# Two attention passes followed by a routed top-two expert feed-forward

A Trainium2 kernel in raw Bass, and a series of changes to it. Each change is traced through the code, then its result is given.

Per image the kernel normalises, runs two attention passes on the tensor engine with high and low operand parts, and stores token rows in `acc_d` and `xf_d`. `route` then fills `expert_of`, `fresh`, `gather_at`, `scatter_at` and `slot_w`, and a loop runs over `STEPS` expert steps of 256 slots each, with weights and tokens held in two halves chosen by the step's parity. In each step SP loads weights, Pool gathers rows and scatter-adds results into `acc_d`, Act and Vector and Pool split weights into high and low parts, and PE computes both products. Where `fresh` is 0 the half already holds the right expert, so the engines skip the weight load and the splits and advance the counters instead. Semaphores with fixed counts per step (8 on `ws_act`, 4 on `ws_dve` and `ws_pool`, 32 on `added`) order the engines.

## The inputs

The reference program's inputs, by name, type and shape:

~~~text
x: float32 [4, 256, 32, 32]
L0_conv_gn_weight: float32 [256]
L0_conv_gn_bias: float32 [256]
L0_conv_qkv_w: float32 [768, 256]
L0_conv_qkv_b: float32 [768]
L0_conv_out_w: float32 [256, 256]
L0_conv_out_b: float32 [256]
L1_attn_qW1: float32 [256, 256]
L1_attn_qW2: float32 [256, 256]
L1_attn_kW1: float32 [256, 256]
L1_attn_kW2: float32 [256, 256]
L1_attn_vW1: float32 [256, 256]
L1_attn_vW2: float32 [256, 256]
L1_attn_aWq: float32 [256, 256]
L1_attn_aWk: float32 [256, 256]
L1_attn_aWv: float32 [256, 256]
L1_attn_Wout: float32 [256, 256]
L1_ffn_gate_w: float32 [256, 8]
L1_ffn_w1: float32 [8, 256, 1024]
L1_ffn_b1: float32 [8, 1024]
L1_ffn_w2: float32 [8, 1024, 256]
L1_ffn_b2: float32 [8, 256]
L1_ffn_ln_g: float32 [256]
L1_ffn_ln_b: float32 [256]
~~~

## The kernel

This version passes the check below. Parts that the changes do not touch are left out, as marked.

~~~python
from contextlib import ExitStack
import concourse.bass as bass
from concourse import mybir
P = 128
ALU = mybir.AluOpType
ACT = mybir.ActivationFunctionType
AXX = mybir.AxisListType.X
F32 = mybir.dt.float32
F32R = mybir.dt.float32r
I32 = mybir.dt.int32
PASSES = ((0, 0), (0, 1), (1, 0))
WQ, WK, Q1, K1, V1, AQ, AK, VO, QA, KA, VA, VB = range(12)
DIRECT = 7
def at(turn, per_turn, n):
    return turn * per_turn + n
def hybrid_block_kernel(nc, x, qT, kT, v_w, oT, qk_b, v_b, out_b, gn, W1, W2T, a_qk, a_vT, Wout,
                        gate_w, w1, b1, w2, b2, ln_g, ln_b, out):
    B, C, T = x.shape
    KC = C // P
    NT = T // P
    HALF = 512
    NH = T // HALF
    TOK = B * T
    TILES = TOK // P
    E = gate_w.shape[1]
    FF = w1.shape[2]
    FC = FF // P
    GROUP = C // 32
    STEP = 256
    SUB = STEP // P
    STEPS = TOK * 2 // STEP + E
    COLS = STEPS * SUB
    GN_EPS = LN_EPS = 1e-5
    SKIP = 2 * TOK
# ... lines 35 to 37 left out
    acc_d = nc.dram_tensor("acc_rows", (TOK, C), F32, kind="Internal").ap()
    xf_d = nc.dram_tensor("xf_rows", (TOK, C), F32, kind="Internal").ap()
# ... lines 40 to 44 left out
    with ctx:
        def psum(name, cols):
            return ctx.enter_context(nc.psum_tensor(name, [P, cols], F32))
        def sem(name):
            return ctx.enter_context(nc.semaphore(name))
        def sb(name, shape, dt=F32, scope=ctx):
            return scope.enter_context(nc.sbuf_tensor(name, shape, dt))
        ps = psum("ps", 8 * 512)
        def bank(n, cols=512, count=1):
            return ps[:, n * 512:(n - 1 + count) * 512 + cols]
# ... lines 55 to 63 left out
        def bs(name, shape, dt=F32):
            return sb(name, shape, dt, batch_scope)
# ... lines 66 to 121 left out
        def rs(name, shape, dt=F32):
            return sb(name, shape, dt, route_scope)
        expert_of = ctx.enter_context(nc.sbuf_tensor("expert_of", [P, STEPS], I32))
        fresh = ctx.enter_context(nc.sbuf_tensor("fresh", [P, STEPS], I32))
# ... lines 126 to 164 left out
        def es(name, shape, dt=F32):
            return sb(name, shape, dt, ex_scope)
# ... lines 167 to 184 left out
        S = {}
        def signal(name):
            S[name] = sem(name)
            return S[name]
# ... lines 189 to 252 left out
        b_in = [signal(f"b_in{n}") for n in range(2)]
        ws_act = signal("ws_act")
        ws_dve = signal("ws_dve")
        ws_pool = signal("ws_pool")
        g_in = [signal(f"g_in{n}") for n in range(2)]
        idx_g = signal("idx_g")
        idx_s = signal("idx_s")
        xt_mm = signal("xt_mm")
        xt_hi = signal("xt_hi")
        xt_lo = signal("xt_lo")
        h_mm = signal("h_mm")
        h_act = signal("h_act")
        h_hi = signal("h_hi")
        h_lo = signal("h_lo")
        y_mm = signal("y_mm")
        y_dve = signal("y_dve")
        y_act = signal("y_act")
        added = signal("added")
        y_free = signal("y_free")
        r_in = [signal(f"r_in{n}") for n in range(2)]
        o_mm = signal("o_mm")
        o_act = signal("o_act")
        o_dve = signal("o_dve")
        o_out = [signal(f"o_out{n}") for n in range(2)]
        R = [("u", 0, 0, 0), ("u", 0, 0, 1), ("u", 1, 0, 0), ("u", 1, 0, 1),
             ("u", 0, 1, 0), ("u", 0, 1, 1), ("u", 1, 1, 0), ("u", 1, 1, 1)]
        R += [("p", 0, n, m) for n in range(NH) for m in range(KC)]
        R += [("u", 2, n, m) for n in range(NH) for m in range(KC)]
        R += [("p", 1, n, m) for n in range(NH) for m in range(KC)]
        R += [("v", 2, j, 0) for j in range(NT // 2)]
        RG = len(R)
        R_DVE = [sum(k != "v" for k, *_ in R[:g + 1]) for g in range(RG)]
        RD = R_DVE[-1]
        R_BANKS = (4, 5, 6, 7)
        block = ctx.enter_context(nc.Block())
        POWS = 1 + NT + 2
        PJ = 12
        def ends(eng, b, semaphores):
            for s in semaphores:
                eng.wait_ge(s, at(b, 1, 1))
        RAW_IN = 14 * 16
        ROW_IN = 9 * 16
        @block.sync
        def _(sp):
# ... lines 297 to 311 left out
            sp.sem_inc(sp_end, 1)
            def image(b, last):
                sp.wait_ge(r_ready, at(b, 1, 1))
                sp.sem_inc(sp_held, 1)
                sp.dma_start(acc_t[:, bass.ds(b * NT, NT), :], tok[:, :, :]).then_inc(stored, 16)
                sp.wait_ge(xf_ready, at(b, 1, 1))
                sp.sem_inc(sp_held, 1)
                sp.dma_start(xf_t[:, bass.ds(b * NT, NT), :], xf[:, :, :]).then_inc(stored, 16)
                if not last:
                    sp.dma_start(xn[:, :, :], x_d[b + 1] if isinstance(b, int) else
                                 x_d[bass.ds(b + 1, 1)].rearrange("b p k t -> (b p) k t")
                                 ).then_inc(x_in, 16)
                sp.wait_ge(stored, at(b, 32, 32))
                sp.sem_inc(sp_end, 1)
            with sp.Fori(0, B - 1) as b:
                image(b, False)
            image(B - 1, True)
            sp.wait_ge(tables, 4)
            ends(sp, B, (pe_end, act_end, dve_end, pool_end))
            def expert_load(s, n, u, first):
                if not first:
                    sp.wait_ge(ws_act, at(s, 8, -8))
                    sp.sem_inc(sp_held, 1)
                    sp.wait_ge(ws_dve, at(s, 4, -4))
                    sp.sem_inc(sp_held, 1)
                    sp.wait_ge(ws_pool, at(s, 4, -4))
                    sp.sem_inc(sp_held, 1)
                e = sp.value_load(expert_of[0:1, bass.ds(s, 1)], min_val=0, max_val=E - 1)
                def weights():
                    sp.dma_start(w1r[:, n, :].rearrange("p (k f) -> p k f", k=KC),
                                 w1_d[bass.ds(e, 1)].rearrange("e p k f -> (e p) k f")).then_inc(w1_in[n], 16)
                    sp.dma_start(w2r[:, n, :].rearrange("p (f c) -> p f c", f=FC),
                                 w2_d[bass.ds(e, 1)].rearrange("e p f c -> (e p) f c")).then_inc(w2_in[n], 16)
                if first:
                    weights()
                else:
                    with sp.If(sp.value_load(fresh[0:1, bass.ds(s, 1)], min_val=0, max_val=1) == 1):
                        weights()
                    with sp.Else():
                        sp.wait_ge(w1_in[n], at(u, 16, 0))
                        sp.sem_inc(w1_in[n], 16)
                        sp.wait_ge(w2_in[n], at(u, 16, 0))
                        sp.sem_inc(w2_in[n], 16)
                if not first:
                    sp.wait_ge(h_act, at(s, FC, -FC))
                    sp.sem_inc(sp_held, 1)
                    sp.wait_ge(y_dve, at(s, 1, -1))
                    sp.sem_inc(sp_held, 1)
                sp.dma_start(b1t[:, n, :], b1[bass.ds(e, 1)].rearrange("e p f -> (e p) f")
                             ).then_inc(b_in[n], 16)
                sp.dma_start(b2t[:, n, :], b2[bass.ds(e, 1), :].to_broadcast((P, C))).then_inc(b_in[n], 16)
            expert_load(0, 0, 0, True)
            expert_load(1, 1, 0, True)
            with sp.Fori(1, STEPS // 2) as i:
                for n in range(2):
                    expert_load(i * 2 + n, n, i, False)
            sp.wait_ge(added, STEPS * SUB * 16)
            ends(sp, B + 1, (pe_end, act_end, dve_end))
            G = TILES // 4
            for g in range(2):
                sp.dma_start(rows[:, g % 2, :, :], acc_t[:, 4 * g:4 * g + 4, :]).then_inc(r_in[g % 2], 16)
            def piece(g, n, more):
                sp.wait_ge(o_act, at(g, 1, 1))
                sp.wait_ge(o_dve, at(g, 1, 1))
                b = g // NH
                sp.dma_start(out_d[b, :, :, n * HALF:(n + 1) * HALF],
                             cols_out[:, n, :, :]).then_inc(o_out[n], 16)
                if more:
                    sp.dma_start(rows[:, n, :, :], acc_t[:, bass.ds((g + 2) * 4, 4), :]).then_inc(r_in[n], 16)
            for g in range(G):
                piece(g, g % 2, g + 2 < G)
# ... lines 383 to 385 left out
        def _(pool):
            g = nc.gpsimd
            made = [0]
            def make(ins):
                made[0] += 1
                ins.then_inc(c_made, 1)
# ... lines 392 to 395 left out
            make(g.iota(iota_i[:, :], pattern=[[1, P]], base=0, channel_multiplier=0))
            pool.wait_ge(c_made, made[0])
            make(g.affine_select(out=ident[:, :], in_=ident[:, :], compare_op=ALU.not_equal, fill=1.0,
                                 base=0, pattern=[[-1, P]], channel_multiplier=1))
# ... lines 400 to 402 left out
            make(g.affine_select(out=wide, in_=wide, compare_op=ALU.is_ge, fill=0.0,
                                 base=0, pattern=[[-GROUP, P // GROUP], [0, GROUP]], channel_multiplier=1))
            pool.wait_ge(c_made, made[0])
            make(g.affine_select(out=wide, in_=wide, compare_op=ALU.is_ge, fill=0.0, base=GROUP - 1,
                                 pattern=[[GROUP, P // GROUP], [0, GROUP]], channel_multiplier=-1))
# ... lines 408 to 410 left out
            def rsqrt(b, n, dst, src):
                pool.wait_ge(pow_in, at(b, POWS, n + 1))
                g.tensor_tensor(dst, src, minus_half[:, 0:src.shape[1]], ALU.pow).then_inc(pow_out, 1)
            with pool.Fori(0, B) as b:
                rsqrt(b, 0, gn_r[:, :], gn_var[:, :])
                for i in range(NT):
                    rsqrt(b, 1 + i, ln_r[:, i:i + 1], ln_eps[:, i:i + 1])
                for i in range(2):
                    rsqrt(b, 1 + NT + i, ln_r[:, :], ln_eps[:, :])
                pool.sem_inc(pool_end, 1)
            ends(pool, B, (pe_end, act_end, dve_end, sp_end))
            g.iota(number_i[:, :], pattern=[[P, TILES]], base=1, channel_multiplier=1).then_inc(num_done, 1)
            pool.wait_ge(num_done, 1)
            g.tensor_copy(number[:, :], number_i[:, :]).then_inc(num_done, 1)
            pool.wait_ge(tables, 4)
            def gather(s, n, first):
                if not first:
                    pool.wait_ge(xt_mm, at(s, 1, -1))
                    pool.sem_inc(pool_held, 1)
                g.tensor_copy(now_g[:, n, :], gather_at[:, bass.ds(s * SUB, SUB)]).then_inc(idx_g, 1)
                pool.wait_ge(idx_g, at(s, 1, 1))
                pool.sem_inc(pool_held, 1)
                for h in range(SUB):
                    g.indirect_dma_start(out=xg[:, n, h, :], out_offset=None, in_=xf_d,
                                         in_offset=bass.IndirectOffsetOnAxis(ap=now_g[:, n, h:h + 1], axis=0),
                                         bounds_check=TOK - 1, oob_is_err=True).then_inc(g_in[n], 16)
            def scatter(s, n, first):
                g.tensor_copy(now_s[:, n, :], scatter_at[:, bass.ds(s * SUB, SUB)]).then_inc(idx_s, 1)
                pool.wait_ge(idx_s, at(s, 1, 1))
                pool.wait_ge(y_act, at(s, 1, 1))
                if not first:
                    pool.wait_ge(added, at(s, SUB * 16, 0))
                pool.sem_inc(y_free, 1)
                for h in range(SUB):
                    g.indirect_dma_start(out=acc_d, out_offset=bass.IndirectOffsetOnAxis(
                        ap=now_s[:, n, h:h + 1], axis=0), in_=y_w[:, n, h, :], in_offset=None,
                        bounds_check=TOK - 1, oob_is_err=False, compute_op=ALU.add).then_inc(added, 16)
            def lo_pieces(s, n, u):
                if isinstance(s, int) and s < 2:
                    split_w2(s, n, u)
                    return
                with pool.If(pool.value_load(fresh[0:1, bass.ds(s, 1)], min_val=0, max_val=1) == 1):
                    split_w2(s, n, u)
                with pool.Else():
                    pool.wait_ge(ws_pool, at(s, 4, 0))
                    pool.sem_inc(ws_pool, 4)
            def split_w2(s, n, u):
                pool.wait_ge(w2_in[n], at(u, 16, 16))
                if not (isinstance(s, int) and s < 2):
                    pool.wait_ge(y_mm, at(s, FC, -FC))
                for f in range(4, 8):
                    pool.wait_ge(ws_act, at(s, 8, f + 1))
                    c = slice((2 * (f - 4)) * C, (2 * (f - 4) + 2) * C)
                    g.tensor_tensor(w2s[n][1][:, :, :].rearrange("p f c -> p (f c)")[:, c], w2r[:, n, c],
                                    w2s[n][0][:, :, :].rearrange("p f c -> p (f c)")[:, c].bitcast(F32),
                                    ALU.subtract).then_inc(ws_pool, 1)
            gather(0, 0, True)
            gather(1, 1, True)
            lo_pieces(0, 0, 0)
            def steps(i, first, last):
                for n in range(2):
                    s = i * 2 + n
                    if not last:
                        gather(s + 2, n, False)
                    if not (first and n == 0):
                        scatter(s - 1, 1 - n, first)
                    if not (last and n == 1):
                        lo_pieces(s + 1, 1 - n, (i if n == 0 else i + 1))
# ... lines 479 to 484 left out
        def _(act):
            a = nc.scalar
            act.wait_ge(w_in, RAW_IN + ROW_IN - 16)
            flat_h = wh[:, :, :, :].rearrange("p w k c -> p w (k c)")
            a.mul(raw[:, 0, :], raw[:, 0, :], C ** -0.5).then_inc(w_hi, 1)
            a.mul(qk_bias[:, 0:KC], qk_bias[:, 0:KC], C ** -0.5).then_inc(w_hi, 1)
            act.wait_ge(w_hi, 1)
            a.copy(flat_h[:, 0:DIRECT, :], raw[:, 0:DIRECT, :]).then_inc(w_hi, 1)
            for n, w in enumerate((VO, QA, KA, VA)):
                act.wait_ge(w_fold, n + 1)
                if w == VA:
                    a.copy(raw_vo[:, :], bank(n)).then_inc(vo_ready, 1)
                a.copy(flat_h[:, w, :], bank(n)).then_inc(w_hi, 1)
            act.wait_ge(w_fold, 5)
            a.copy(flat_h[:, VB, :], bank(4)).then_inc(w_hi, 1)
            act.sem_inc(act_end, 1)
            def image(b):
                def w(s, per, n):
                    act.wait_ge(s, at(b, per, n))
                ends(act, b, (pe_end, dve_end, sp_end))
                for k in range(KC):
# ... lines 506 to 518 left out
                def exp1(i):
                    w(s_max, NT, i + 1)
                    if i >= 2:
                        w(pt_mm, NT, i - 1)
                    a.activation(prob[:, i % 2, :], bank(2 * (i % 2), count=2), ACT.Exp,
                                 bias=neg_max[:, i:i + 1], accum_out=row_sum[:, i:i + 1]).then_inc(p_exp, 1)
                def hi1(i):
                    w(pt_mm, NT, i + 1)
                    if i >= 1:
                        w(av_mm, NT, i)
                    a.copy(pr[0][:, 0, :], bank(4, count=2)).then_inc(pt_hi, 1)
                def hi_tn(h):
                    w(tn_mm, 2, h + 1)
                    a.copy(xs[0][:, :, h * HALF:(h + 1) * HALF],
                           bank(2 * h, count=2).rearrange("p (k t) -> p k t", k=KC)).then_inc(tn_hi, 1)
# ... lines 534 to 557 left out
                def exp2(i):
                    w(s2_max, NT, i + 1)
                    if i >= 2:
                        w(p2_lo, NT, i - 1)
                    a.activation(prob[:, i % 2, :], bank(2 * (i % 2), count=2), ACT.Exp,
                                 bias=neg_max[:, i:i + 1], accum_out=row_sum[:, i:i + 1]).then_inc(p2_exp, 1)
                def hi2(i):
                    w(p2_exp, NT, i + 1)
                    if i >= 2:
                        w(av2_mm, NT, i - 1)
                    a.copy(pr[0][:, i % 2, :], prob[:, i % 2, :]).then_inc(p2_hi, 1)
# ... lines 569 to 576 left out
            with act.Fori(0, B) as b:
                image(b)
            act.wait_ge(top_done, 2)
            a.activation(exps[:, :, :], scratch[:, :, :], ACT.Exp).then_inc(exp_done, 1)
            act.wait_ge(tables, 4)
            def w_piece(s, n, u, f):
                first = isinstance(s, int) and s < 2
                if f < 4:
                    if f == 0:
                        act.wait_ge(w1_in[n], at(u, 16, 16))
                        if not first:
                            act.wait_ge(h_mm, at(s, FC, -FC))
                    dst = w1s[n][0][:, :, :].rearrange("p k f -> p (k f)")
                    src = w1r
                else:
                    if f == 4:
                        act.wait_ge(w2_in[n], at(u, 16, 16))
                        if not first:
                            act.wait_ge(y_mm, at(s, FC, -FC))
                    dst = w2s[n][0][:, :, :].rearrange("p f c -> p (f c)")
                    src = w2r
                c = slice((f % 4) * 512, (f % 4 + 1) * 512)
                a.copy(dst[:, c], src[:, n, c]).then_inc(ws_act, 1)
            def x_hi(s, n):
                act.wait_ge(xt_mm, at(s, 1, 1))
                a.copy(xt[n][0][:, :, :].rearrange("p k t -> p (k t)"), bank(6)).then_inc(xt_hi, 1)
            for f in range(8):
                w_piece(0, 0, 0, f)
            x_hi(0, 0)
            def steps(i, first, last):
                for n in range(2):
                    s = i * 2 + n
                    act.wait_ge(b_in[n], at(i, 32, 32))
                    if last and n == 1:
                        chunks(i, n, first, last, False)
                    elif first and n == 0:
                        chunks(i, n, first, last, True)
                    else:
                        with act.If(act.value_load(fresh[0:1, bass.ds(s + 1, 1)], min_val=0, max_val=1) == 1):
                            chunks(i, n, first, last, True)
                        with act.Else():
                            act.wait_ge(ws_act, at(s, 8, 8))
                            act.sem_inc(ws_act, 8)
                            chunks(i, n, first, last, False)
            def chunks(i, n, first, last, split):
                if True:
                    s = i * 2 + n
                    for f in range(FC):
                        gi = n * FC + f
                        act.wait_ge(h_mm, at(i, 2 * FC, gi + 1))
                        if not (first and gi < 4):
                            act.wait_ge(h_lo, at(i, 2 * FC, gi - 3))
                        a.activation(h32[:, gi % 4, :], bank(gi % 4, STEP), ACT.Gelu,
                                     bias=b1t[:, n, f:f + 1]).then_inc(h_act, 1)
                        if split:
                            w_piece(s + 1, 1 - n, (i if n == 0 else i + 1), f)
                        if f == 4 and not (last and n == 1):
                            x_hi(s + 1, 1 - n)
                        if f == 3 and not (first and n == 0):
                            y_scale(s - 1, 1 - n, first)
            def y_scale(s, n, first):
                act.wait_ge(y_dve, at(s, 1, 1))
                if not first:
                    act.wait_ge(y_free, at(s, 1, 0))
                for h in range(SUB):
                    ins = a.activation(y_w[:, n, h, :], y_b[:, h, :], ACT.Copy,
                                       scale=slot_w[:, bass.ds(s * SUB + h, 1)])
                ins.then_inc(y_act, 1)
            steps(0, True, False)
            with act.Fori(1, STEPS // 2 - 1) as i:
                steps(i, False, False)
            steps(STEPS // 2 - 1, False, True)
            y_scale(STEPS - 1, 1, False)
            act.sem_inc(act_end, 1)
            for gi in range(TILES // 4):
                act.wait_ge(o_mm, gi + 1)
                if gi >= 2:
                    act.wait_ge(o_out[gi % 2], gi // 2 * 16)
                a.copy(cols_out[:, gi % 2, 0, :], bank(2 * (gi % 2))).then_inc(o_act, 1)
        def route(dve, v):
            done = [0]
            def step(ins):
                done[0] += 1
                ins.then_inc(own_r, 1)
            def settle():
                dve.wait_ge(own_r, done[0])
            def wide(a):
                return a.unsqueeze(2).to_broadcast((P, TILES, E))
# ... lines 665 to 725 left out
            settle()
            v.tensor_scalar(expert_of[:, :], expert_f[:, :], float(E - 1), None, ALU.min).then_inc(tables, 1)
            dve.wait_ge(tables, 1)
            v.tensor_tensor(fresh[:, 2:STEPS], expert_of[:, 2:STEPS], expert_of[:, 0:STEPS - 2],
                            ALU.not_equal).then_inc(tables, 1)
            rank = bank(0, TILES * E).rearrange("p (t e) -> p t e", e=E)
            step(v.tensor_tensor(slot_all[:, :, :], rank, prefix[src][:, :, :], ALU.add))
# ... lines 733 to 759 left out
            dve.wait_ge(pick_mm, 2 * TILES)
            v.tensor_copy(slot_w[:, :], bank(2)[:, COLS:2 * COLS]).then_inc(tables, 1)
            step(v.tensor_scalar(at_f[:, :], bank(2)[:, 0:COLS], -1.0, None, ALU.add))
            settle()
            step(v.tensor_scalar(gather_at[:, :], at_f[:, :], 0.0, None, ALU.max))
            step(v.tensor_scalar(at_m[:, :], at_f[:, :], 0.0, float(SKIP), ALU.is_lt, ALU.mult))
            settle()
            v.tensor_tensor(scatter_at[:, :], at_f[:, :], at_m[:, :], ALU.add).then_inc(tables, 1)
        @block.vector
        def _(dve):
# ... lines 770 to 772 left out
            def step(ins):
                count[0] += 1
                ins.then_inc(own, 1)
            def settle():
                dve.wait_ge(own, count[0] if turn[0] is None else at(turn[0], OWN_B, OWN_P + count[0]))
            def settle_aggr():
                settle()
                v.memset(spare[:, :], 0.0)
# ... lines 781 to 800 left out
            def image(b):
                turn[0] = b
                def w(s, per, n):
                    dve.wait_ge(s, at(b, per, n))
# ... lines 805 to 852 left out
                def max1(i):
                    w(s_mm, NT, i + 1)
                    v.tensor_reduce(neg_max[:, i:i + 1], bank(2 * (i % 2), count=2), AXX, ALU.max,
                                    negate=True).then_inc(s_max, 1)
                def lo1(i):
                    w(pt_mm, NT, i + 1)
                    step(v.tensor_tensor(x_row[:, i % 2, :], bank(6 + i % 2)[:, C:2 * C], o_row[:, :], ALU.add))
                    step(v.reciprocal(row_inv[:, i:i + 1], row_sum[:, i:i + 1]))
                    w(pt_hi, NT, i + 1)
                    v.tensor_tensor(pr[1][:, 0, :], bank(4, count=2), pr[0][:, 0, :].bitcast(F32),
                                    ALU.subtract).then_inc(pt_lo, 1)
                def out1(i):
                    w(av_mm, NT, i + 1)
                    settle()
                    v.scalar_tensor_tensor(tok[:, i, :], bank(6 + i % 2)[:, 0:C], row_inv[:, i:i + 1],
                                           x_row[:, i % 2, :], ALU.mult, ALU.add).then_inc(t_done, 1)
                    w(t_done, NT, i + 1)
                    step(v.bn_stats(ln_bn[:, i, :], tok[:, i, :]))
                    settle_aggr()
                    step(v.bn_aggr(ln_mv[:, i, :], ln_bn[:, i, :]))
                    settle()
                    v.tensor_scalar(ln_eps[:, i:i + 1], ln_mv[:, i, 1:2], LN_EPS, None,
                                    ALU.add).then_inc(pow_in, 1)
                def norm1(i):
                    w(pow_out, POWS, i + 2)
                    v.tensor_scalar(tn[:, i, :], tok[:, i, :], ln_mv[:, i, 0:1], ln_r[:, i:i + 1],
                                    ALU.subtract, ALU.mult).then_inc(tn_tok, 1)
                def lo_tn(h):
                    w(tn_hi, 2, h + 1)
                    c = slice(h * HALF, (h + 1) * HALF)
                    v.tensor_tensor(xs[1][:, :, c], bank(2 * h, count=2).rearrange("p (k t) -> p k t", k=KC),
                                    xs[0][:, :, c].bitcast(F32), ALU.subtract).then_inc(tn_lo, 1)
# ... lines 885 to 916 left out
                def max2(i):
                    w(s2_mm, NT, i + 1)
                    v.tensor_reduce(neg_max[:, i:i + 1], bank(2 * (i % 2), count=2), AXX, ALU.max,
                                    negate=True).then_inc(s2_max, 1)
                def lo2(i):
                    w(p2_hi, NT, i + 1)
                    if i >= 2:
                        w(av2_mm, NT, i - 1)
                    v.tensor_tensor(pr[1][:, i % 2, :], prob[:, i % 2, :], pr[0][:, i % 2, :].bitcast(F32),
                                    ALU.subtract).then_inc(p2_lo, 1)
                def values2(i):
                    w(p2_exp, NT, i + 1)
                    if i >= 2:
                        w(av2_mm, NT, i - 1)
                    step(v.reciprocal(row_inv[:, i:i + 1], row_sum[:, i:i + 1]))
                    settle()
                    step(v.tensor_scalar(vk[0][:, i % 2, :], v32[:, i, :], row_inv[:, i:i + 1], None, ALU.mult))
                    settle()
                    v.scalar_tensor_tensor(vk[1][:, i % 2, :], v32[:, i, :], row_inv[:, i:i + 1],
                                           vk[0][:, i % 2, :].bitcast(F32), ALU.mult,
                                           ALU.subtract).then_inc(v2_done, 1)
# ... lines 938 to 981 left out
            route(dve, v)
            def w_piece(s, n, u, f):
                first = isinstance(s, int) and s < 2
                if f == 0:
                    dve.wait_ge(w1_in[n], at(u, 16, 16))
                    if not first:
                        dve.wait_ge(h_mm, at(s, FC, -FC))
                dve.wait_ge(ws_act, at(s, 8, f + 1))
                c = slice(f * 512, (f + 1) * 512)
                v.tensor_tensor(w1s[n][1][:, :, :].rearrange("p k f -> p (k f)")[:, c], w1r[:, n, c],
                                w1s[n][0][:, :, :].rearrange("p k f -> p (k f)")[:, c].bitcast(F32),
                                ALU.subtract).then_inc(ws_dve, 1)
            def x_lo(s, n):
                dve.wait_ge(xt_hi, at(s, 1, 1))
                v.tensor_tensor(xt[n][1][:, :, :].rearrange("p k t -> p (k t)"), bank(6),
                                xt[n][0][:, :, :].rearrange("p k t -> p (k t)").bitcast(F32),
                                ALU.subtract).then_inc(xt_lo, 1)
            def y_bias(s, n, first):
                dve.wait_ge(y_mm, at(s, FC, FC))
                if not first:
                    dve.wait_ge(y_act, at(s, 1, 0))
                ins = v.tensor_tensor(y_b[:, :, :], bank(4 + n).rearrange("p (h c) -> p h c", h=SUB),
                                      b2t[:, n:n + 1, :].to_broadcast((P, SUB, C)), ALU.add)
                ins.then_inc(y_dve, 1)
            for f in range(4):
                w_piece(0, 0, 0, f)
            x_lo(0, 0)
            def steps(i, first, last):
                for n in range(2):
                    s = i * 2 + n
                    if last and n == 1:
                        chunks(i, n, first, last, False)
                    elif first and n == 0:
                        chunks(i, n, first, last, True)
                    else:
                        with dve.If(dve.value_load(fresh[0:1, bass.ds(s + 1, 1)], min_val=0, max_val=1) == 1):
                            chunks(i, n, first, last, True)
                        with dve.Else():
                            dve.wait_ge(ws_dve, at(s, 4, 4))
                            dve.sem_inc(ws_dve, 4)
                            chunks(i, n, first, last, False)
            def chunks(i, n, first, last, split):
                if True:
                    s = i * 2 + n
                    for f in range(FC):
                        gi = n * FC + f
                        dve.wait_ge(h_act, at(i, 2 * FC, gi + 1))
                        if not (first and n == 0):
                            dve.wait_ge(y_mm, at(i, 2 * FC, gi + 1 - FC))
                        v.tensor_copy(hs[0][:, f, :], h32[:, gi % 4, :]).then_inc(h_hi, 1)
                        dve.wait_ge(h_hi, at(i, 2 * FC, gi + 1))
                        v.tensor_tensor(hs[1][:, f, :], h32[:, gi % 4, :], hs[0][:, f, :].bitcast(F32),
                                        ALU.subtract).then_inc(h_lo, 1)
                        if f == 2 and not (first and n == 0):
                            y_bias(s - 1, 1 - n, first)
                        if split and f < 4:
                            w_piece(s + 1, 1 - n, (i if n == 0 else i + 1), f)
                        if f == 4 and not (last and n == 1):
                            x_lo(s + 1, 1 - n)
            steps(0, True, False)
            with dve.Fori(1, STEPS // 2 - 1) as i:
                steps(i, False, False)
            steps(STEPS // 2 - 1, False, True)
            y_bias(STEPS - 1, 1, False)
            dve.sem_inc(dve_end, 1)
            for gi in range(TILES // 4):
                dve.wait_ge(o_mm, gi + 1)
                if gi >= 2:
# ... lines 1050 to 1052 left out
        def _(pe):
            t = nc.tensor
            def three(out, left, right, first=True, last=True, **more):
                for n, (l, r) in enumerate(PASSES):
                    ins = t.matmul(out, left[l], right[r], start=first and n == 0, stop=last and n == 2, **more)
                return ins
            def weight(slot, k, m):
                return [w[:, slot, k, m * P:(m + 1) * P] for w in (wh, wl)]
            def weight_row(slot, k):
                return [w[:, slot, k, :] for w in (wh, wl)]
            def fold(n, left, right):
                for m in range(KC):
                    for k in range(KC):
                        ins = t.matmul(bank(n)[:, m * C:(m + 1) * C], left[:, k * C + m * P:k * C + (m + 1) * P],
                                       right[:, k * C:(k + 1) * C], start=(k == 0), stop=(k == KC - 1))
                ins.then_inc(w_fold, 1)
            pe.wait_ge(w_in, RAW_IN + ROW_IN - 16)
            fold(0, raw[:, 7, :], raw[:, 8, :])
            fold(1, raw[:, 9, :], raw[:, 5, :])
            fold(2, raw[:, 10, :], raw[:, 6, :])
            fold(3, raw[:, 12, :], raw[:, 13, :])
            pe.wait_ge(vo_ready, 1)
            fold(4, raw[:, 11, :], raw_vo[:, :])
            pe.wait_ge(vb_ready, KC)
            for k in range(KC):
                ins = t.matmul(bank(5, C), vb_wide[:, k, :], raw[:, 8, k * C:(k + 1) * C],
                               start=(k == 0), stop=(k == KC - 1))
            ins.then_inc(w_fold, 1)
            pe.wait_ge(c_made, CONSTANTS)
            pe.wait_ge(w_lo, 6)
            pe.sem_inc(pe_end, 1)
            def image(b):
                def w(s, per, n):
                    pe.wait_ge(s, at(b, per, n))
                ends(pe, b, (act_end, dve_end))
                w(gn_stat, 2, 1)
                t.matmul(bank(7)[:, 0:2 * KC], same_group[:, :], gn_mv[:, :, :].rearrange("p k s -> p (k s)"),
                         start=True, stop=True).then_inc(gn_mm, 1)
                w(gn_stat, 2, 2)
                t.matmul(bank(7)[:, 8:8 + KC], same_group[:, :], gn_d2[:, :],
                         start=True, stop=True).then_inc(gn_mm, 1)
                w(xn_lo, KC, KC)
                for gi in range(PJ):
# ... lines 1096 to 1111 left out
                def scores(i, rows_of, cols_of, signal_):
                    for n in range(NH):
                        for k in range(KC):
                            ins = three(bank(2 * (i % 2) + n), [a[:, k, i * P:(i + 1) * P] for a in rows_of],
                                        [a[:, k, n * HALF:(n + 1) * HALF] for a in cols_of], k == 0, k == KC - 1)
                    ins.then_inc(signal_, 1)
# ... lines 1118 to 1130 left out
                def mix1(i):
                    w(pt_lo, NT, i + 1)
                    for j in range(NT):
                        ins = three(bank(6 + i % 2)[:, 0:C], [a[:, 0, j * P:(j + 1) * P] for a in pr],
                                    [a[:, j, :] for a in vs], j == 0, j == NT - 1)
                    ins.then_inc(av_mm, 1)
                def turn_tn(h):
                    w(tn_tok, NT, 4 * h + 4)
                    for k in range(KC):
                        for j in range(4):
                            ins = t.transpose(bank(2 * h + k)[:, j * P:(j + 1) * P],
                                              tn[:, 4 * h + j, k * P:(k + 1) * P], ident[:, :])
                    ins.then_inc(tn_mm, 1)
# ... lines 1144 to 1191 left out
                def mix2(i):
                    w(p2_lo, NT, i + 1)
                    w(v2_done, NT, i + 1)
                    if i == 0:
                        w(r_act, RG, RG)
                        w(r_dve, RD, RD)
                    for j in range(NT):
                        ins = three(bank(4 + j // 2)[:, j % 2 * C:(j % 2 + 1) * C],
                                    [a[:, i % 2, j * P:(j + 1) * P] for a in pr],
                                    [a[:, i % 2, :] for a in vk], i == 0 and j % 2 == 0, i == NT - 1,
                                    skip_group_check=True)
                    ins.then_inc(av2_mm, 1)
# ... lines 1204 to 1224 left out
                ins.then_inc(g_mm, 1)
                pe.sem_inc(pe_end, 1)
            with pe.Fori(0, B) as b:
                image(b)
            pe.wait_ge(top_done, 3)
            flat = either[:, :, :].rearrange("p t e -> p (t e)")
            t.matmul(bank(0, TILES * E), before[:, :], flat, start=True, stop=True)
            t.matmul(bank(1, TILES * E), ones[:, :], flat, start=True, stop=True).then_inc(rank_mm, 1)
            for j in range(2 * TILES):
                pe.wait_ge(pick_done, j + 1)
                t.matmul(bank(2, 2 * COLS), pick_lo[:, j % 4, :],
                         pick_hi[:, j % 4, :, :].rearrange("p a c -> p (a c)"),
                         start=(j == 0), stop=(j == 2 * TILES - 1)).then_inc(pick_mm, 1)
            pe.wait_ge(tables, 4)
            def x_turn(s, n, u):
                pe.wait_ge(g_in[n], at(u, SUB * 16, SUB * 16))
                if not (isinstance(s, int) and s == 0):
                    pe.wait_ge(xt_lo, at(s, 1, 0))
                for k in range(KC):
                    for h in range(SUB):
                        ins = t.transpose(bank(6)[:, k * STEP + h * P:k * STEP + (h + 1) * P],
                                          xg[:, n, h, k * P:(k + 1) * P], ident[:, :])
                ins.then_inc(xt_mm, 1)
            def first_product(i, s, n, f, new):
                gi = n * FC + f
                if f == 0:
                    pe.wait_ge(xt_lo, at(s, 1, 1))
                    pe.wait_ge(ws_dve, at(s, 4, 4))
                if not (new and gi < 4):
                    pe.wait_ge(h_act, at(i, 2 * FC, gi - 3))
                for k in range(KC):
                    ins = three(bank(gi % 4, STEP), [a[:, k, f * P:(f + 1) * P] for a in w1s[n % 2]],
                                [a[:, k, :] for a in xt[n % 2]], k == 0, k == KC - 1)
                ins.then_inc(h_mm, 1)
            def second_product(i, s, n, f, new):
                gi = n * FC + f
                pe.wait_ge(h_lo, at(i, 2 * FC, gi + 1))
                if f % 2 == 0:
                    pe.wait_ge(ws_act, at(s, 8, 5 + f // 2))
                    pe.wait_ge(ws_pool, at(s, 4, 1 + f // 2))
                if f == 0:
                    if not new:
                        pe.wait_ge(y_dve, at(s, 1, -1))
                for h in range(SUB):
                    ins = three(bank(4 + n)[:, h * C:(h + 1) * C], [a[:, f, h * P:(h + 1) * P] for a in hs],
                                [a[:, f, :] for a in w2s[n]], f == 0 and h == 0, f == FC - 1,
                                skip_group_check=True)
                ins.then_inc(y_mm, 1)
            AHEAD = 2
            x_turn(0, 0, 0)
            for f in range(AHEAD):
                first_product(0, 0, 0, f, True)
            def steps(i, first, last):
                for gi in range(2 * FC):
                    n, f = gi // FC, gi % FC
                    s = i * 2 + n
                    if f == 3 and not (last and n == 1):
                        x_turn(s + 1, 1 - n, (i if n == 0 else i + 1))
                    ahead = gi + AHEAD
                    if not (last and ahead >= 2 * FC):
                        na, fa = ahead // FC, ahead % FC
                        first_product(i, i * 2 + na, na, fa, first)
                    second_product(i, s, n, f, first)
# ... lines 1288 to 1292 left out
            for gi in range(TILES // 4):
                pe.wait_ge(r_in[gi % 2], (gi // 2 + 1) * 16)
                if gi == 0:
                    ends(pe, B + 1, (act_end, dve_end))
                if gi >= 2:
                    pe.wait_ge(o_act, gi - 1)
                    pe.wait_ge(o_dve, gi - 1)
                for k in range(KC):
                    for j in range(4):
# ... lines 1302 to 1304 left out
CONSTANTS = 10
OWN_P = 1
OWN_B = 123
def kernel(**inputs):
# ... lines 1309 to 1313 left out
    B, C, H, W = x.shape
    def chunks(v):
        return v.reshape(-1, P).T
    qkv_w, qkv_b = a["L0_conv_qkv_w"], a["L0_conv_qkv_b"]
    E, F = a["L1_ffn_b1"].shape
# ... lines 1319 to 1335 left out
    for name, v in args.items():
        v = np.ascontiguousarray(v)
        arrays[f"in_{name}"] = v
        aps[name] = nc.dram_tensor(f"in_{name}", v.shape, mybir.dt.from_np(v.dtype), kind="ExternalInput").ap()
    aps["out"] = nc.dram_tensor("out_tokens", (B, C, H * W), F32, kind="ExternalOutput").ap()
# ... lines 1341 to 1344 left out
~~~

## The check

Each version is built for the chip and then run in the instruction-level simulator with its race detector on. The run must end, and the outputs must be finite and agree with the reference within bounds. A version can fail by a data race (a PSUM bank conflict among them), a semaphore race, a deadlock, NaN or inf, wrong values, a read of memory that it has not written, or a refusal by the build. The simulator fills memory that was never written with NaN and refuses most reads of bytes that still belong to an earlier tile.

## Change 1, to the kernel above

~~~diff
--- before.py
+++ after.py
@@ -268,7 +268,6 @@
         y_dve = signal("y_dve")
         y_act = signal("y_act")
         added = signal("added")
-        y_free = signal("y_free")
         r_in = [signal(f"r_in{n}") for n in range(2)]
         o_mm = signal("o_mm")
         o_act = signal("o_act")
@@ -328,7 +327,7 @@
             image(B - 1, True)
             sp.wait_ge(tables, 4)
             ends(sp, B, (pe_end, act_end, dve_end, pool_end))
-            def expert_load(s, n, u, first):
+            def expert_load(s, n, first):
                 if not first:
                     sp.wait_ge(ws_act, at(s, 8, -8))
                     sp.sem_inc(sp_held, 1)
@@ -348,9 +347,7 @@
                     with sp.If(sp.value_load(fresh[0:1, bass.ds(s, 1)], min_val=0, max_val=1) == 1):
                         weights()
                     with sp.Else():
-                        sp.wait_ge(w1_in[n], at(u, 16, 0))
                         sp.sem_inc(w1_in[n], 16)
-                        sp.wait_ge(w2_in[n], at(u, 16, 0))
                         sp.sem_inc(w2_in[n], 16)
                 if not first:
                     sp.wait_ge(h_act, at(s, FC, -FC))
@@ -360,11 +357,11 @@
                 sp.dma_start(b1t[:, n, :], b1[bass.ds(e, 1)].rearrange("e p f -> (e p) f")
                              ).then_inc(b_in[n], 16)
                 sp.dma_start(b2t[:, n, :], b2[bass.ds(e, 1), :].to_broadcast((P, C))).then_inc(b_in[n], 16)
-            expert_load(0, 0, 0, True)
-            expert_load(1, 1, 0, True)
+            expert_load(0, 0, True)
+            expert_load(1, 1, True)
             with sp.Fori(1, STEPS // 2) as i:
                 for n in range(2):
-                    expert_load(i * 2 + n, n, i, False)
+                    expert_load(i * 2 + n, n, False)
             sp.wait_ge(added, STEPS * SUB * 16)
             ends(sp, B + 1, (pe_end, act_end, dve_end))
             G = TILES // 4
@@ -424,11 +421,10 @@
             g.tensor_copy(number[:, :], number_i[:, :]).then_inc(num_done, 1)
             pool.wait_ge(tables, 4)
             def gather(s, n, first):
+                g.tensor_copy(now_g[:, n, :], gather_at[:, bass.ds(s * SUB, SUB)]).then_inc(idx_g, 1)
+                pool.wait_ge(idx_g, at(s, 1, 1))
                 if not first:
                     pool.wait_ge(xt_mm, at(s, 1, -1))
-                    pool.sem_inc(pool_held, 1)
-                g.tensor_copy(now_g[:, n, :], gather_at[:, bass.ds(s * SUB, SUB)]).then_inc(idx_g, 1)
-                pool.wait_ge(idx_g, at(s, 1, 1))
                 pool.sem_inc(pool_held, 1)
                 for h in range(SUB):
                     g.indirect_dma_start(out=xg[:, n, h, :], out_offset=None, in_=xf_d,
@@ -440,7 +436,7 @@
                 pool.wait_ge(y_act, at(s, 1, 1))
                 if not first:
                     pool.wait_ge(added, at(s, SUB * 16, 0))
-                pool.sem_inc(y_free, 1)
+                pool.sem_inc(pool_held, 1)
                 for h in range(SUB):
                     g.indirect_dma_start(out=acc_d, out_offset=bass.IndirectOffsetOnAxis(
                         ap=now_s[:, n, h:h + 1], axis=0), in_=y_w[:, n, h, :], in_offset=None,
@@ -452,7 +448,6 @@
                 with pool.If(pool.value_load(fresh[0:1, bass.ds(s, 1)], min_val=0, max_val=1) == 1):
                     split_w2(s, n, u)
                 with pool.Else():
-                    pool.wait_ge(ws_pool, at(s, 4, 0))
                     pool.sem_inc(ws_pool, 4)
             def split_w2(s, n, u):
                 pool.wait_ge(w2_in[n], at(u, 16, 16))
@@ -615,7 +610,6 @@
                         with act.If(act.value_load(fresh[0:1, bass.ds(s + 1, 1)], min_val=0, max_val=1) == 1):
                             chunks(i, n, first, last, True)
                         with act.Else():
-                            act.wait_ge(ws_act, at(s, 8, 8))
                             act.sem_inc(ws_act, 8)
                             chunks(i, n, first, last, False)
             def chunks(i, n, first, last, split):
@@ -637,7 +631,7 @@
             def y_scale(s, n, first):
                 act.wait_ge(y_dve, at(s, 1, 1))
                 if not first:
-                    act.wait_ge(y_free, at(s, 1, 0))
+                    act.wait_ge(added, at(s, SUB * 16, -SUB * 16))
                 for h in range(SUB):
                     ins = a.activation(y_w[:, n, h, :], y_b[:, h, :], ACT.Copy,
                                        scale=slot_w[:, bass.ds(s * SUB + h, 1)])
@@ -1017,7 +1011,6 @@
                         with dve.If(dve.value_load(fresh[0:1, bass.ds(s + 1, 1)], min_val=0, max_val=1) == 1):
                             chunks(i, n, first, last, True)
                         with dve.Else():
-                            dve.wait_ge(ws_dve, at(s, 4, 4))
                             dve.sem_inc(ws_dve, 4)
                             chunks(i, n, first, last, False)
             def chunks(i, n, first, last, split):
~~~

The change drops `y_free` for a wait on `added`, removes the waits before the `Else` increments, and moves the `now_g` copy ahead of the `xt_mm` wait in `gather`. Two things are to be checked: whether the earlier gathers that use `now_g[:, n, :]` have finished before the copy overwrites it, and whether every counted `ws_act` copy has completed before `act.sem_inc(ws_act, 8)`.

`gather(0, 0, True)` issues two indirect DMAs that take row indices from `now_g[:, 0, :]` and add 16 each to `g_in[0]`. The next write of that half is the `tensor_copy` in `gather(2, 0, False)`, first in Pool's `steps(0, True, False)`. Before it Pool has waited for `idx_g`, for `w2_in[0]`, and for `ws_act` at 5 to 8, whose weight copies depend on no gather. Only `pool.wait_ge(xt_mm, at(s, 1, -1))` leads back to the DMAs, through `x_turn(0, 0, 0)` and its wait for `g_in[0]` at 32, and it now stands behind the copy. The Trainium skill, "DMA: Bandwidth & Descriptors", names the completion semaphore as the ordering a DMA offers. The copy overwrites indices that a gather may still read: a data race on `now_g`.

Act's weight copies count on completion, while `act.sem_inc(ws_act, 8)` acts from the sequencer with no wait covering copies `f` 4 to 7. That is a second fault. Its first chance follows all eight chunks of step 0, whereas the `now_g` copy comes directly after `lo_pieces(0, 0, 0)`.

Verdict: it fails with a data race.

Result: the version failed with a data race.

~~~text
RaceCondition: Single-core race (core 0)
WRITE(now_g) without proper synchronization with prior op READ(now_g) that updates g_in0 to 16, but this WRITE only waited on g_in0 >= 0.
Prior Instruction I-430 :  PL DMACopy out=[dt.float32@xg_set:[[1024, 128], [1, 256]]] in=[dt.float32@xf_rows_set:[[256, 4096], [1, 256]], dt.int32@now_g_set:[[4, 128], [1, 1]], R[Pool_val_4095_428]] queue=qPoolDynamic mode=Copy oob_is_err=True cce_op=AluOpType.bypass single_packet=False ant_dge_precooked=False  update:S[g_in0]+=16
Current Instruction I-452 :  PL TensorCopy out=[dt.int32@now_g_set:[[4, 128], [1, 2]]] in=[dt.int32@gather_at_set+4:[[80, 128], [1, 2]]]  update:S[idx_g]++1
~~~

## Change 2, to the kernel above

~~~diff
--- before.py
+++ after.py
@@ -268,7 +268,6 @@
         y_dve = signal("y_dve")
         y_act = signal("y_act")
         added = signal("added")
-        y_free = signal("y_free")
         r_in = [signal(f"r_in{n}") for n in range(2)]
         o_mm = signal("o_mm")
         o_act = signal("o_act")
@@ -328,7 +327,7 @@
             image(B - 1, True)
             sp.wait_ge(tables, 4)
             ends(sp, B, (pe_end, act_end, dve_end, pool_end))
-            def expert_load(s, n, u, first):
+            def expert_load(s, n, first):
                 if not first:
                     sp.wait_ge(ws_act, at(s, 8, -8))
                     sp.sem_inc(sp_held, 1)
@@ -348,9 +347,7 @@
                     with sp.If(sp.value_load(fresh[0:1, bass.ds(s, 1)], min_val=0, max_val=1) == 1):
                         weights()
                     with sp.Else():
-                        sp.wait_ge(w1_in[n], at(u, 16, 0))
                         sp.sem_inc(w1_in[n], 16)
-                        sp.wait_ge(w2_in[n], at(u, 16, 0))
                         sp.sem_inc(w2_in[n], 16)
                 if not first:
                     sp.wait_ge(h_act, at(s, FC, -FC))
@@ -360,11 +357,11 @@
                 sp.dma_start(b1t[:, n, :], b1[bass.ds(e, 1)].rearrange("e p f -> (e p) f")
                              ).then_inc(b_in[n], 16)
                 sp.dma_start(b2t[:, n, :], b2[bass.ds(e, 1), :].to_broadcast((P, C))).then_inc(b_in[n], 16)
-            expert_load(0, 0, 0, True)
-            expert_load(1, 1, 0, True)
+            expert_load(0, 0, True)
+            expert_load(1, 1, True)
             with sp.Fori(1, STEPS // 2) as i:
                 for n in range(2):
-                    expert_load(i * 2 + n, n, i, False)
+                    expert_load(i * 2 + n, n, False)
             sp.wait_ge(added, STEPS * SUB * 16)
             ends(sp, B + 1, (pe_end, act_end, dve_end))
             G = TILES // 4
@@ -440,7 +437,7 @@
                 pool.wait_ge(y_act, at(s, 1, 1))
                 if not first:
                     pool.wait_ge(added, at(s, SUB * 16, 0))
-                pool.sem_inc(y_free, 1)
+                pool.sem_inc(pool_held, 1)
                 for h in range(SUB):
                     g.indirect_dma_start(out=acc_d, out_offset=bass.IndirectOffsetOnAxis(
                         ap=now_s[:, n, h:h + 1], axis=0), in_=y_w[:, n, h, :], in_offset=None,
@@ -452,7 +449,6 @@
                 with pool.If(pool.value_load(fresh[0:1, bass.ds(s, 1)], min_val=0, max_val=1) == 1):
                     split_w2(s, n, u)
                 with pool.Else():
-                    pool.wait_ge(ws_pool, at(s, 4, 0))
                     pool.sem_inc(ws_pool, 4)
             def split_w2(s, n, u):
                 pool.wait_ge(w2_in[n], at(u, 16, 16))
@@ -637,7 +633,7 @@
             def y_scale(s, n, first):
                 act.wait_ge(y_dve, at(s, 1, 1))
                 if not first:
-                    act.wait_ge(y_free, at(s, 1, 0))
+                    act.wait_ge(added, at(s, SUB * 16, -SUB * 16))
                 for h in range(SUB):
                     ins = a.activation(y_w[:, n, h, :], y_b[:, h, :], ACT.Copy,
                                        scale=slot_w[:, bass.ds(s * SUB + h, 1)])
@@ -1017,7 +1013,6 @@
                         with dve.If(dve.value_load(fresh[0:1, bass.ds(s + 1, 1)], min_val=0, max_val=1) == 1):
                             chunks(i, n, first, last, True)
                         with dve.Else():
-                            dve.wait_ge(ws_dve, at(s, 4, 4))
                             dve.sem_inc(ws_dve, 4)
                             chunks(i, n, first, last, False)
             def chunks(i, n, first, last, split):
~~~

The change replaces `y_free` with a wait on `added` in `y_scale`, and removes the waits before the `Else` increments of `w1_in`, `w2_in`, `ws_pool` and `ws_dve`. Two things are to be checked: whether earlier increments of those four semaphores have landed before each bare `sem_inc`, and whether the `added` threshold guarantees that the scatter reading `y_w[:, n, :, :]` two steps earlier has completed.

In `expert_load`, `sp.wait_ge(ws_act, at(s, 8, -8))` requires all Act counts of step `s - 2`, the slot's previous step. If that step loaded weights, Act's pieces 0 and 4 had waited for `w1_in[n]` and `w2_in[n]` at `16u`. If it took the `Else`, SP made the increments itself, and the last loading step was covered by an earlier such wait. Act's `Else` keeps its own wait, so `ws_act` never runs ahead.

For `ws_pool`, `scatter` puts the `now_s` copy behind the four subtractions and waits for `idx_s` before the next `lo_pieces`. For `ws_dve`, Vector's copies of `f` 4 to 7 follow its four subtractions and are waited for through `h_hi`. The Trainium skill, "PSUM — Partial Sum Buffer", calls both queues strict FIFO, so each bare increment starts from a full count.

`scatter(s)` issues its DMAs, 32 counts together, once `added` is at `32s`. `y_scale(s)` waits for `32s - 32`, the sum of scatters 0 to `s - 2`; scatter `s - 1` starts only once that sum is reached. Scatter `s - 2` is the last reader of that half of `y_w`.

Verdict: it passes the check.

Result: the version passed the check.

## Change 3, to the kernel above

~~~diff
--- before.py
+++ after.py
@@ -268,7 +268,6 @@
         y_dve = signal("y_dve")
         y_act = signal("y_act")
         added = signal("added")
-        y_free = signal("y_free")
         r_in = [signal(f"r_in{n}") for n in range(2)]
         o_mm = signal("o_mm")
         o_act = signal("o_act")
@@ -438,23 +437,14 @@
                 g.tensor_copy(now_s[:, n, :], scatter_at[:, bass.ds(s * SUB, SUB)]).then_inc(idx_s, 1)
                 pool.wait_ge(idx_s, at(s, 1, 1))
                 pool.wait_ge(y_act, at(s, 1, 1))
-                if not first:
-                    pool.wait_ge(added, at(s, SUB * 16, 0))
-                pool.sem_inc(y_free, 1)
+                pool.sem_inc(pool_held, 1)
                 for h in range(SUB):
                     g.indirect_dma_start(out=acc_d, out_offset=bass.IndirectOffsetOnAxis(
                         ap=now_s[:, n, h:h + 1], axis=0), in_=y_w[:, n, h, :], in_offset=None,
                         bounds_check=TOK - 1, oob_is_err=False, compute_op=ALU.add).then_inc(added, 16)
+                    pool.wait_ge(added, at(s, SUB * 16, (h + 1) * 16))
+                    pool.sem_inc(pool_held, 1)
             def lo_pieces(s, n, u):
-                if isinstance(s, int) and s < 2:
-                    split_w2(s, n, u)
-                    return
-                with pool.If(pool.value_load(fresh[0:1, bass.ds(s, 1)], min_val=0, max_val=1) == 1):
-                    split_w2(s, n, u)
-                with pool.Else():
-                    pool.wait_ge(ws_pool, at(s, 4, 0))
-                    pool.sem_inc(ws_pool, 4)
-            def split_w2(s, n, u):
                 pool.wait_ge(w2_in[n], at(u, 16, 16))
                 if not (isinstance(s, int) and s < 2):
                     pool.wait_ge(y_mm, at(s, FC, -FC))
@@ -637,7 +627,7 @@
             def y_scale(s, n, first):
                 act.wait_ge(y_dve, at(s, 1, 1))
                 if not first:
-                    act.wait_ge(y_free, at(s, 1, 0))
+                    act.wait_ge(added, at(s, SUB * 16, -SUB * 16))
                 for h in range(SUB):
                     ins = a.activation(y_w[:, n, h, :], y_b[:, h, :], ACT.Copy,
                                        scale=slot_w[:, bass.ds(s * SUB + h, 1)])
~~~

The change makes `scatter` wait for each accumulating DMA after issuing it, makes `lo_pieces` split on every step regardless of `fresh`, and replaces `y_free` with `added`. Two things are to be checked: whether accumulating DMAs into `acc_d` stay ordered across steps without the wait at entry, and whether `w2r` and `w2s[n][0]` are valid, and `w2s[n][1]` unread, whenever `lo_pieces` runs.

Each scatter DMA adds 16 to `added`. After DMA `h` of step `s`, Pool waits for `at(s, SUB * 16, (h + 1) * 16)`, that is `32s + 16` and then `32s + 32`. One accumulating DMA is thus complete before the next is issued, inside a step and across steps, since `scatter(s + 1)` begins with `added` at `32s + 32`. The removed entry wait asked for a count already reached. `y_scale(s)` waits for `32s - 32`, which includes both DMAs of step `s - 2`, the last readers of its `y_w` half.

With `fresh` at 0 the slot keeps the expert of step `s - 2`, so `w2r[:, n, c]` and `w2s[n][0]` are unchanged. SP's `Else` supplies the 16 on `w2_in[n]` and Act's `Else` the 8 on `ws_act`, so the waits in `lo_pieces` pass and the subtraction rewrites equal values. `pool.wait_ge(y_mm, at(s, FC, -FC))` requires `8s - 8`, after which step `s - 2` no longer reads `w2s[n][1]`. A reload for step `s + 2` waits for `ws_pool` at `4s + 4`, and Act's new copies wait for that reload.

Verdict: it passes the check.

Result: the version passed the check.

## Change 4, to the kernel above

~~~diff
--- before.py
+++ after.py
@@ -268,7 +268,6 @@
         y_dve = signal("y_dve")
         y_act = signal("y_act")
         added = signal("added")
-        y_free = signal("y_free")
         r_in = [signal(f"r_in{n}") for n in range(2)]
         o_mm = signal("o_mm")
         o_act = signal("o_act")
@@ -440,7 +439,7 @@
                 pool.wait_ge(y_act, at(s, 1, 1))
                 if not first:
                     pool.wait_ge(added, at(s, SUB * 16, 0))
-                pool.sem_inc(y_free, 1)
+                pool.sem_inc(pool_held, 1)
                 for h in range(SUB):
                     g.indirect_dma_start(out=acc_d, out_offset=bass.IndirectOffsetOnAxis(
                         ap=now_s[:, n, h:h + 1], axis=0), in_=y_w[:, n, h, :], in_offset=None,
@@ -637,7 +636,7 @@
             def y_scale(s, n, first):
                 act.wait_ge(y_dve, at(s, 1, 1))
                 if not first:
-                    act.wait_ge(y_free, at(s, 1, 0))
+                    act.wait_ge(added, at(s, SUB * 16, -SUB * 16))
                 for h in range(SUB):
                     ins = a.activation(y_w[:, n, h, :], y_b[:, h, :], ACT.Copy,
                                        scale=slot_w[:, bass.ds(s * SUB + h, 1)])
@@ -1235,7 +1234,7 @@
                 t.matmul(bank(2, 2 * COLS), pick_lo[:, j % 4, :],
                          pick_hi[:, j % 4, :, :].rearrange("p a c -> p (a c)"),
                          start=(j == 0), stop=(j == 2 * TILES - 1)).then_inc(pick_mm, 1)
-            pe.wait_ge(tables, 4)
+            pe.wait_ge(tables, 3)
             def x_turn(s, n, u):
                 pe.wait_ge(g_in[n], at(u, SUB * 16, SUB * 16))
                 if not (isinstance(s, int) and s == 0):
@@ -1259,10 +1258,9 @@
             def second_product(i, s, n, f, new):
                 gi = n * FC + f
                 pe.wait_ge(h_lo, at(i, 2 * FC, gi + 1))
-                if f % 2 == 0:
-                    pe.wait_ge(ws_act, at(s, 8, 5 + f // 2))
-                    pe.wait_ge(ws_pool, at(s, 4, 1 + f // 2))
                 if f == 0:
+                    pe.wait_ge(ws_act, at(s, 8, 8))
+                    pe.wait_ge(ws_pool, at(s, 4, 4))
                     if not new:
                         pe.wait_ge(y_dve, at(s, 1, -1))
                 for h in range(SUB):
~~~

The change lowers the tensor engine's `tables` wait to 3, gathers the `ws_act` and `ws_pool` waits of `second_product` at `f == 0`, and replaces `y_free` with `added`. Two things are to be checked: whether all vector reads of `bank(2)` in `route` are ordered before `first_product` writes it, and whether all eight `ws_act` and four `ws_pool` counts can arrive before the step's first `second_product`.

`route` reads `bank(2)` for `slot_w`, which takes `tables` to 3, and afterwards for `at_f`. The lowered wait covers only the first read. PE's next action is `x_turn(0, 0, 0)`, which waits for `g_in[0]` at 32. Those counts come from `gather(0, 0, True)`, issued after Pool's own `pool.wait_ge(tables, 4)`. The fourth count belongs to `scatter_at`, which follows a `settle()` behind `at_f`. So both reads are over before `first_product` with `f` 2, the first write of `bank(2)`, follows on PE.

Act makes the eight `ws_act` counts of step `s` during its chunks of step `s - 1`. The last needs the first product `f` 7 of step `s - 1`, which PE issues two chunks ahead, and `h_lo` of `f` 3. Pieces 4 to 7, and Pool's four subtractions, need `y_mm` at `8s - 8`, from step `s - 2`. Pool's `scatter(s - 2)` needs `y_act`, made at `f` 3 of step `s - 1`. None of these waits for a second product of step `s`, so no circle closes. Step 0's pieces precede the loops. The counts `8s + 8` and `4s + 4` exceed or equal every threshold that was dropped. In `y_scale(s)` the wait for `added` at `32s - 32` holds until scatters 0 to `s - 2` are complete, since scatter `s - 1` starts only once that count is reached.

Verdict: it passes the check.

Result: the version passed the check.

## Change 5, to the kernel above

~~~diff
--- before.py
+++ after.py
@@ -268,7 +268,6 @@
         y_dve = signal("y_dve")
         y_act = signal("y_act")
         added = signal("added")
-        y_free = signal("y_free")
         r_in = [signal(f"r_in{n}") for n in range(2)]
         o_mm = signal("o_mm")
         o_act = signal("o_act")
@@ -348,9 +347,7 @@
                     with sp.If(sp.value_load(fresh[0:1, bass.ds(s, 1)], min_val=0, max_val=1) == 1):
                         weights()
                     with sp.Else():
-                        sp.wait_ge(w1_in[n], at(u, 16, 0))
                         sp.sem_inc(w1_in[n], 16)
-                        sp.wait_ge(w2_in[n], at(u, 16, 0))
                         sp.sem_inc(w2_in[n], 16)
                 if not first:
                     sp.wait_ge(h_act, at(s, FC, -FC))
@@ -440,7 +437,7 @@
                 pool.wait_ge(y_act, at(s, 1, 1))
                 if not first:
                     pool.wait_ge(added, at(s, SUB * 16, 0))
-                pool.sem_inc(y_free, 1)
+                pool.sem_inc(pool_held, 1)
                 for h in range(SUB):
                     g.indirect_dma_start(out=acc_d, out_offset=bass.IndirectOffsetOnAxis(
                         ap=now_s[:, n, h:h + 1], axis=0), in_=y_w[:, n, h, :], in_offset=None,
@@ -637,7 +634,7 @@
             def y_scale(s, n, first):
                 act.wait_ge(y_dve, at(s, 1, 1))
                 if not first:
-                    act.wait_ge(y_free, at(s, 1, 0))
+                    act.wait_ge(added, at(s, SUB * 16, -SUB * 16))
                 for h in range(SUB):
                     ins = a.activation(y_w[:, n, h, :], y_b[:, h, :], ACT.Copy,
                                        scale=slot_w[:, bass.ds(s * SUB + h, 1)])
~~~

The change removes the waits before the `Else` increments of `w1_in` and `w2_in` in `expert_load`, and has `y_scale` wait on `added` instead of `y_free`. Two things are to be checked: whether `added` at its new threshold proves the scatter reading the same half of `y_w` complete, and whether earlier weight DMAs have finished their increments of `w1_in[n]` and `w2_in[n]` before each `sem_inc`.

`scatter(s)` passes `pool.wait_ge(added, at(s, SUB * 16, 0))` before issuing two DMAs of 16 counts each, except for step 0, which starts from zero. So `added` cannot exceed `32s` until scatters 0 to `s - 1` are complete. `y_scale(s)` waits for `32s - 32`: both DMAs of scatter `s - 2` are in, and scatter `s - 1` cannot have supplied any of that sum. Scatter `s - 2` was the last reader of `y_w[:, n, :, :]`. For step 2 this means 32, the whole of scatter 0.

In `expert_load`, SP waits for `ws_act` at `8s - 8` before its `If`, which takes in all eight counts of step `s - 2`. Where that step loaded weights, Act's pieces 0 and 4 counted only after `w1_in[n]` and `w2_in[n]` had reached `16u`. Where it did not, SP made both increments itself, and the last loading step was covered by the same wait two steps after it. SP's waits for `ws_dve` and `ws_pool` at `4s - 4` likewise put Vector and Pool past their waits. Each `sem_inc` then moves `16u` to `16u + 16`.

Verdict: it passes the check.

Result: the version passed the check.
